# A change to a kernel

A Trainium2 kernel in Tile for eight cores. Each change is traced through the code before it is run; then its result is given, and at the end why.

## The inputs

From the reference program:

~~~python
kernel_name = 'mk_adaln_d1_jaxref_r4_cf851a'
_drawn_inputs = setup_float32
def setup_float32(seed: int=0):
    np.random.seed(seed)
    _w = jnp.asarray
    def _L0_attn_setup():
        import jax, jax.numpy as jnp
        import numpy as np
        B, SQ, H = (2, 512, 512)
        NH = 16
        HN = H // NH
        key = jax.random.key(0)
        ks = jax.random.split(key, 6)
        query = jax.random.normal(ks[0], (B, SQ, H), dtype=jnp.float32)
        k_in = jax.random.normal(ks[1], (B, SQ, H), dtype=jnp.float32)
        v_in = jax.random.normal(ks[2], (B, SQ, H), dtype=jnp.float32)
        Wqkv = jax.random.normal(ks[3], (3 * H, H), dtype=jnp.float32) * (1.0 / np.sqrt(H))
        Wproj = jax.random.normal(ks[4], (H, H), dtype=jnp.float32) * (1.0 / np.sqrt(H))
        bproj = jnp.zeros((H,), dtype=jnp.float32)
        return {'query': query, 'key': k_in, 'value': v_in, 'Wqkv': Wqkv, 'Wproj': Wproj, 'bproj': bproj}
    _L0_attn_in = _L0_attn_setup()
    def _L0_ffn_setup():
        import jax, jax.numpy as jnp
        import numpy as np
        B, S, D, H = (4, 512, 512, 2048)
        def fwht(x):
            orig_shape = x.shape
            n = orig_shape[-1]
            x = x.reshape(-1, n)
            h = 1
            while h < n:
                xb = x.reshape(-1, n // (2 * h), 2, h)
                a = xb[:, :, 0, :]
                b = xb[:, :, 1, :]
                x = jnp.stack([a + b, a - b], axis=2).reshape(-1, n)
                h *= 2
            scale = jnp.asarray(1.0 / np.sqrt(n), dtype=x.dtype)
            return (x * scale).reshape(orig_shape)
        key = jax.random.key(0)
        kx, k1, k2, k3 = jax.random.split(key, 4)
        x = jax.random.normal(kx, (B, S, D), dtype=jnp.float32)
        W1 = jax.random.normal(k1, (H, D), dtype=jnp.float32) * (1.0 / np.sqrt(D))
        W2 = jax.random.normal(k2, (D, H), dtype=jnp.float32) * (1.0 / np.sqrt(H))
        W3 = jax.random.normal(k3, (H, D), dtype=jnp.float32) * (1.0 / np.sqrt(D))
        return {'x': x, 'W1': W1, 'W2': W2, 'W3': W3}
    _L0_ffn_in = _L0_ffn_setup()
    _L0_c = _w((lambda *s: np.random.randn(*s).astype(np.float32) * 0.05)(2, 512))
    _L0_wmod = _w((lambda *s: np.random.randn(*s).astype(np.float32) * 0.05)(512, 6 * 512) * 512 ** (-0.5))
    _d = {'L0_attn_query': _L0_attn_in['query'], 'L0_attn_key': _L0_attn_in['key'], 'L0_attn_value': _L0_attn_in['value'], 'L0_attn_Wqkv': _L0_attn_in['Wqkv'], 'L0_attn_Wproj': _L0_attn_in['Wproj'], 'L0_attn_bproj': _L0_attn_in['bproj'], 'L0_ffn_W1': _L0_ffn_in['W1'], 'L0_ffn_W2': _L0_ffn_in['W2'], 'L0_ffn_W3': _L0_ffn_in['W3'], 'L0_c': _L0_c, 'L0_wmod': _L0_wmod}
    _x0 = _d['L0_attn_query']
    _d['L0_attn_query'] = jax.random.normal(jax.random.fold_in(jax.random.key(0), 1), (2, 2048, 512), dtype=_x0.dtype)
    del _x0
    return _d
def setup_float32(seed=0):
    import zlib
    import numpy as np
    out = dict(_drawn_inputs(seed))
    spreads = {'L0_attn_bproj': (0.0, 1.191)}
    factors = {'L0_attn_Wqkv': 3.951, 'L0_attn_Wproj': 3.93}
    for name, (base, spread) in spreads.items():
        noise = np.random.default_rng([zlib.crc32(name.encode()), seed]).standard_normal(out[name].shape)
        drawn = base * np.exp(spread * noise) if base else spread * noise
        out[name] = jnp.asarray(drawn.astype(out[name].dtype))
    for name, factor in factors.items():
        out[name] = (out[name] * factor).astype(out[name].dtype)
    return out
def setup_inputs():
    return {k: jnp.asarray(v).astype(jnp.bfloat16) for k, v in setup_float32(0).items()}
~~~

## The kernel

This version passes the check below. Parts that the changes do not touch are left out, as marked.

~~~python
import contextlib
import numpy as np
import ml_dtypes
import concourse.bass as bass
import concourse.tile as tile
from concourse import mybir
BF = mybir.dt.bfloat16
F32 = mybir.dt.float32
AF = mybir.ActivationFunctionType
ALU = mybir.AluOpType
ET = mybir.EngineType
GROUPS = [list(range(8))]
NORM = 1.0 / float(np.sqrt(32.0))
SHIFT = 62.0
EPS = 1e-5
PIECES = [(0, 64), (512, 64), (1024, 64), (1536, 64)]
PIECE_OF = [0, 0, 1, 1, 2, 2, 3, 3]
LAST_QC = (1, 3, 5, 7)
def input_shard_spec():
    eight = ("core_a", "core_b", "hbm")
    return {
        "L0_ffn_W1": (eight, None),
        "L0_ffn_W3": (eight, None),
        "L0_ffn_W2": (eight, None),
        "L0_attn_Wproj": (eight, None),
    }
def _hadamard(n):
    h = np.ones((1, 1), np.float32)
    while h.shape[0] < n:
        h = np.block([[h, h], [h, -h]])
    return h
def kernel(tc, ins, outs):
# ... lines 33 to 45 left out
    with contextlib.ExitStack() as st:
        const = st.enter_context(tc.sbuf_pool(name="const", bufs=1))
        work = st.enter_context(tc.sbuf_pool(name="work", bufs=2))
        ppool = st.enter_context(tc.sbuf_pool(name="ppool", bufs=2))
        psum = st.enter_context(tc.psum_pool(name="psum", bufs=1))
        pv = {}
        spool = [None, None]
        rot = [["MA", "MB"], 0]
        held = [None]
        def open_phase(name, banks):
            if spool[0] is not None:
                spool[1].close()
            spool[1] = contextlib.ExitStack()
            spool[0] = spool[1].enter_context(tc.psum_pool(name=name, bufs=1))
            rot[0] = banks
            rot[1] = 0
        slow = {}
        last = [None]
        now = [0]
        pending = {}
        def mtile(shape, dtype, name):
            banks = rot[0]
            order = [banks[(rot[1] + i) % len(banks)] for i in range(len(banks))]
            order = [t for t in order if t != held[0]]
            tag = next((t for t in order if slow.get(t, 0) <= now[0]), order[0])
            rot[1] = banks.index(tag) + 1
            last[0] = tag
            slow.pop(tag, None)
            if tag in pending:
                pending.pop(tag)()
            return (psum if tag in ("MA", "MB") else spool[0]).tile(shape, dtype, name=name, tag=tag)
        def hold():
            held[0] = last[0]
        def release():
            held[0] = None
        st.callback(lambda: spool[1].close())
        open_phase("psA", ["MA", "MC"])
        xb = [const.tile([128, 8, 512], BF, name=f"xb{i}", tag="og", bufs=2) for i in range(2)]
        wm = [const.tile([128, 4, 512], BF, name=f"wm{i}", tag="fw", bufs=2) for i in range(2)]
        wmr = const.tile([128, 4, 256], BF, name="wmr")
        call = const.tile([12, 128], BF, name="call")
        ident = const.tile([128, 128], BF, name="ident")
        had = const.tile([128, 128], BF, name="had")
        bp = const.tile([1, 512], BF, name="bp")
        xr = const.tile([128, 4, 512], BF, name="xr")
        def load_x(eng, n0, n):
            eng.dma_start(
                out=xb[n0 // 8][:, n0 % 8 : n0 % 8 + n, :],
                in_=xf[bass.ds(b_own * 2048 + 128 * n0, 128 * n), :].rearrange("(n p) d -> p n d", p=128),
            )
# ... lines 96 to 104 left out
        WT = const.tile([128, 4, 4, 96], BF, name="WT")
# ... lines 106 to 111 left out
        mhalf = const.tile([128, 4], F32, name="mhalf")
        nc.vector.memset(mhalf[:], -0.5)
        Vaug = const.tile([128, 16, 4, 33], BF, name="Vaug")
        nc.vector.memset(Vaug[:, :, :, 32:33], 1.0)
        ones = const.tile([1, 128], BF, name="ones")
        nc.vector.memset(ones[:], 1.0)
        warm = const.tile([128, 512], BF, name="warm")
        nc.vector.memset(warm[:], 0.0)
        hT = const.tile([128, 4, 2048], BF, name="hT")
        mv = const.tile([128, 16, 2], F32, name="mv")
        KT = const.tile([128, 2048], BF, name="KT")
        QT = const.tile([128, 2048], BF, name="QT")
        WR = const.tile([128, 4, 3, 128], BF, name="WR")
        sT = const.tile([128, 12], BF, name="sT")
        msc = const.tile([128, 8], F32, name="msc")
        def pe_warm(n):
            wt = psum.tile([128, 512], F32, name="wt", tag="PV")
            for _ in range(n):
                nc.tensor.matmul(wt[:], warm[:, 0:128], warm[:], start=True, stop=True)
        xns = {}
        def ln_chunk(j):
            xc = xb[j // 2][:, 4 * (j % 2) : 4 * (j % 2) + 4, :]
            xn = work.tile([128, 4, 512], BF, name="xn")
            stt = work.tile([128, 4, 6], F32, name="stt")
            ve = work.tile([128, 4], F32, name="ve")
            rs = work.tile([128, 4], F32, name="rs")
# ... lines 138 to 152 left out
        def h_chunk(j, engs):
            xn = xns.pop(j)
            for c2 in range(2):
                T = mtile([128, 2, 512], BF, "T")
# ... lines 157 to 178 left out
        def mod_own():
            th = const.tile([12, 128], F32, name="th")
            nc.scalar.activation(out=th[:], in_=call[:], func=AF.Tanh, scale=0.5)
            sl = const.tile([12, 128], F32, name="sl")
            slb = const.tile([12, 128], BF, name="slb")
# ... lines 184 to 202 left out
        def reorder_w():
            for t, eng in ((1, nc.scalar), (0, nc.gpsimd), (2, nc.scalar)):
                o = WR[:, :, t, :].rearrange("p c (i d) -> p c i d", i=4)
                i = WT[:, :, :, 32 * t : 32 * t + 32]
                if eng is nc.scalar:
                    eng.copy(o, i)
                else:
                    eng.tensor_copy(o, i)
        W13s = const.tile([128, 2, 4, 256], BF, name="W13s")
        W2s = const.tile([128, 16, 64], BF, name="W2s")
        Wps = const.tile([128, 4, 64], BF, name="Wps")
        W13 = const.tile([128, 8, 2, 4, 256], BF, name="W13")
        W2g = const.tile([128, 8, 16, 64], BF, name="W2g")
        PM = const.tile([128, 8, 512], BF, name="PM")
        pms = const.tile([128, 512], BF, name="pms")
        ga = const.tile([128, 512], F32, name="ga")
        gb = const.tile([128, 512], F32, name="gb")
        cb1 = const.tile([128, 512], F32, name="cb1")
        sb = const.tile([128, 512], F32, name="sb")
        def broadcast(dst, src, pattern="R p f -> S p R f", stream=None):
            with tc.collective(replica_groups=GROUPS, shared_outs=[dst], sems=1, stream=stream) as cc:
                inc = cc.remote_dma_broadcast_einops(dst, src, remote_sem=cc.sems[0], repeat=pattern)
                cc.wait_inc(cc.sems[0], inc, acquire=[dst])
        def weights_load():
            nc.sync.dma_start_transpose(out=W2s[:], in_=ins["L0_ffn_W2"][:, :])
# ... lines 228 to 238 left out
        W2h = const.tile([128, 16, 64], BF, name="W2h")
        had16 = [None]
        def weights_gp():
            srep = const.tile([128, 4, 2, 64], BF, name="srep")
            cur = W2s
            for s in range(4):
                h = 1 << s
                nxt = const.tile([128, 16, 64], BF if s == 3 else F32, name=f"fw{s}", tag="fw", bufs=2)
# ... lines 247 to 259 left out
        def weights_w13():
            broadcast(
                W13[:].rearrange("p r a b c -> p r (a b c)"), W13s[:].rearrange("p a b c -> p (a b c)")
            )
        def weights_pe():
            srep, cur = had16[0]
            ps_r = mtile([128, 256], F32, "ps_r")
            for k in range(4):
                nc.tensor.matmul(ps_r[:], srep[:, k, :, :], wmr[:, k, :], start=(k == 0), stop=(k == 3))
            nc.vector.tensor_copy(pms[:, 256:512], ps_r[:])
            yield ("c", 1024)
            for hh in range(2):
                ps_h = mtile([128, 8, 64], F32, "ps_h")
                nc.tensor.matmul(ps_h[:], had[:], cur[:, 8 * hh : 8 * hh + 8, :], start=True, stop=True)
                nc.vector.tensor_copy(W2h[:, 8 * hh : 8 * hh + 8, :], ps_h[:])
                yield ("c", 512)
            broadcast(PM[:], pms[:])
            broadcast(W2g[:].rearrange("p r a b -> p r (a b)"), W2h[:].rearrange("p a b -> p (a b)"))
        def weights_post():
            mods = PM[:, :, 256:512].rearrange("p (m h) f -> p m h f", h=2)
            def guard(dst, m):
                sg = work.tile([128, 512], F32, name="sg", tag="tA")
                d = dst[:].rearrange("p (h f) -> p h f", h=2)
                s_ = sg[:].rearrange("p (h f) -> p h f", h=2)
                nc.vector.tensor_scalar(s_, mods[:, m], 0.0, 0.5, op0=ALU.is_ge, op1=ALU.subtract)
                nc.vector.scalar_tensor_tensor(d, mods[:, m], -1.0, mods[:, m], op0=ALU.mult, op1=ALU.max)
                nc.vector.scalar_tensor_tensor(d, d, 0.25, s_, op0=ALU.max, op1=ALU.mult)
            guard(ga, 0)
            guard(gb, 3)
            nc.gpsimd.tensor_copy(sb[:].rearrange("p (h f) -> p h f", h=2), mods[:, 1])
            nc.gpsimd.tensor_scalar(
                cb1[:].rearrange("p (h f) -> p h f", h=2), mods[:, 2], 1.0, None, op0=ALU.add
            )
        def proj_t(t, j, dst):
            for ch in range(4):
                nc.tensor.matmul(
                    dst, WR[:, ch, t, :], hT[:, ch, 512 * j : 512 * j + 512], start=(ch == 0), stop=(ch == 3)
                )
        def k_chunk(j, dst, eng=None):
            proj_t(1, j, dst)
            if eng == "a":
                nc.scalar.copy(KT[:, 512 * j : 512 * j + 512], dst)
            else:
                nc.vector.tensor_copy(KT[:, 512 * j : 512 * j + 512], dst)
        def q_chunk(j, dst, eng=None):
            proj_t(0, j, dst)
            nc.vector.tensor_copy(QT[:, 512 * j : 512 * j + 512], dst)
        def v_chunk(j, dst, eng=None):
            for t in range(4):
                n = 4 * j + t
                for ch in range(4):
                    nc.tensor.matmul(
                        dst[:, 128 * t : 128 * t + 128],
                        hT[:, ch, 128 * n : 128 * n + 128],
                        WR[:, ch, 2, :],
                        start=(ch == 0),
                        stop=(ch == 3),
                    )
            o = Vaug[:, 4 * j : 4 * j + 4, :, 0:32]
            i = dst.rearrange("p (t h d) -> p t h d", t=4, h=4)
            if eng == "a":
                nc.scalar.copy(o, i)
            else:
                nc.vector.tensor_copy(o, i)
        hid = const.tile([128, 16, 128], BF, name="hid")
        units = [
            (qc, ktp, h) for j in range(4) for qc in range(2) for ktp in (2 * j, 2 * j + 1) for h in range(4)
        ]
        units += [(qc, ktp, h) for qc in range(2, 8) for ktp in range(8) for h in range(4)]
        NA = 32
        groups = [units[2 * i : 2 * i + 2] for i in range(NA)]
        i = 2 * NA
        while i < len(units):
            n = 3 if len(groups) % 2 == 0 else 2
            groups.append(units[i : i + n])
            i += n
        NG = len(groups)
        rstat = const.tile([128, 2, 8], F32, name="rstat")
        nc.vector.memset(rstat[:], 1.0)
        send = [const.tile([128, 8, 64], BF, name=f"send{J}") for J in range(4)]
        recv = [const.tile([128, 8, 64], BF, name=f"recv{J}") for J in range(4)]
        P_tiles = {}
        fillers = []
        events = []
        def emit_qk(g):
            us = groups[g]
            S = spool[0].tile([128, len(us), 512], F32, name="S", tag=f"S{g % 2}")
            for kk in range(2):
                for u, (qc, ktp, h) in enumerate(us):
                    kt = 2 * ktp + kk
                    nc.tensor.matmul(
                        S[:, u, 256 * kk : 256 * kk + 256],
                        KT[32 * h : 32 * h + 32, 128 * kt : 128 * kt + 128],
                        QT[32 * h : 32 * h + 32, 256 * qc : 256 * qc + 256],
                        start=True,
                        stop=True,
                    )
            P = ppool.tile([128, len(us), 512], BF, name="P", tag=f"P{g % 2}")
            nc.scalar.activation(out=P[:], in_=S[:], func=AF.Exp, scale=NORM, bias=-SHIFT)
            P_tiles[g] = P
        def emit_pv(g, between=None):
            P = P_tiles.pop(g)
            for u, (qc, ktp, h) in enumerate(groups[g]):
                if ktp == 0 and h == 0:
                    if between is not None:
                        between()
                    pv[qc] = psum.tile([128, 2, 4, 33], F32, name="PV", tag="MB" if qc == 1 else "PV")
                for kk in range(2):
                    for qb in range(2):
                        kt = 2 * ktp + kk
                        nc.tensor.matmul(
                            pv[qc][:, qb, h, :],
                            P[:, u, 256 * kk + 128 * qb : 256 * kk + 128 * qb + 128],
                            Vaug[:, kt, h, :],
                            start=(kt == 0 and h == 0 and qb == 0),
                            stop=(kt == 15 and h == 3 and qb == 1),
                            skip_group_check=True,
                        )
                if ktp == 7 and h == 3:
                    finish_pv(qc)
                    events.append((now[0] + 2, finish_qc, qc))
                    if qc in LAST_QC:
                        events.append((now[0] + 5, start_ffn, PIECE_OF[qc]))
                    if qc in (2, 4):
                        fillers.insert(0, q_filler(qc // 2 + 1))
        def start_ffn(p):
            blocked[0] = 0
            fillers.insert(0, ffn_a(p))
            fillers.append(ffn_b(p, now[0] + 8))
        norm_ctx = {}
        bad = const.tile([128, 16], BF, name="bad")
        bads = const.tile([128, 8, 16], BF, name="bads")
        flag = const.tile([1, 1], mybir.dt.int32, name="flag")
        def guard_send():
            nc.vector.tensor_scalar(bad[:, 0:8], rstat[:, 0, :], 1e30, None, op0=ALU.is_gt)
            nc.vector.tensor_scalar(bad[:, 8:16], rstat[:, 1, :], 1e-30, None, op0=ALU.is_lt)
            broadcast(bads[:], bad[:], stream="bad")
        def guard_flag():
            pb = mtile([1, 128], F32, "pb")
            nc.tensor.matmul(
                pb[:], Vaug[:, 0, 0, 32:33], bads[:].rearrange("p r f -> p (r f)"), start=True, stop=True
            )
            fm = work.tile([1, 1], F32, name="fm", bufs=1)
            nc.vector.tensor_reduce(fm[:], pb[:], axis=mybir.AxisListType.X, op=ALU.max)
            nc.vector.tensor_scalar(flag[:], fm[:], 1.0, None, op0=ALU.min)
        def exact_attention(qt):
            ctx = work.tile([128, 4, 32], BF, name="ctxs", tag="ctx")
            for h in range(4):
                r = slice(32 * h, 32 * h + 32)
                S = spool[0].tile([128, 2048], F32, name="SS", tag="SS")
                for c in range(4):
                    nc.tensor.matmul(
                        S[:, 512 * c : 512 * c + 512],
                        QT[r, 128 * qt : 128 * qt + 128],
                        KT[r, 512 * c : 512 * c + 512],
                        start=True,
                        stop=True,
                    )
                mx = work.tile([128, 1], F32, name="mx", bufs=1)
                nc.vector.tensor_reduce(mx[:], S[:], axis=mybir.AxisListType.X, op=ALU.max)
                nb = work.tile([128, 1], F32, name="nb", bufs=1)
                nc.vector.tensor_scalar(nb[:], mx[:], -NORM, None, op0=ALU.mult)
                P = const.tile([128, 2048], BF, name="Ps", tag="og", bufs=2)
                nc.scalar.activation(out=P[:], in_=S[:], func=AF.Exp, scale=NORM, bias=nb[:])
                PT = const.tile([128, 16, 128], BF, name="PTs", tag="og", bufs=2)
                for k2 in range(2):
                    tp = spool[0].tile([128, 8, 128], BF, name="tps", tag="TT")
                    for k in range(8):
                        kt = 8 * k2 + k
                        nc.tensor.transpose(tp[:, k, :], P[:, 128 * kt : 128 * kt + 128], ident[:])
                    nc.vector.tensor_copy(PT[:, 8 * k2 : 8 * k2 + 8, :], tp[:])
                p = psum.tile([128, 33], F32, name="pvs", tag="PV")
                for kt in range(16):
                    nc.tensor.matmul(p[:], PT[:, kt, :], Vaug[:, kt, h, :], start=(kt == 0), stop=(kt == 15))
                rl = work.tile([128, 1], F32, name="rls", bufs=1)
                nc.vector.reciprocal(rl[:], p[:, 32:33])
                nc.vector.tensor_scalar(ctx[:, h, :], p[:, 0:32], rl[:], None, op0=ALU.mult)
            pt = mtile([128, 128], BF, "pts")
            nc.tensor.transpose(pt[:], ctx[:].rearrange("p h d -> p (h d)"), ident[:])
            s0 = 2 * (qt % 4)
            nc.vector.tensor_copy(send[qt // 4][:, s0 : s0 + 2, :].rearrange("p s t -> p (s t)"), pt[:])
        def finish_pv(qc):
            p = pv.pop(qc)
            rl = work.tile([128, 8], F32, name="rl")
            nc.vector.reciprocal(rl[:], p[:, :, :, 32].rearrange("p a b -> p (a b)"))
            ctx = work.tile([128, 2, 4, 32], BF, name="ctx")
            nc.vector.tensor_tensor(
                ctx[:].rearrange("p a b d -> p (a b) d"),
                p[:, :, :, 0:32].rearrange("p a b d -> p (a b) d"),
                rl[:].unsqueeze(2).to_broadcast([128, 8, 32]),
                ALU.mult,
            )
            nc.vector.tensor_tensor(rstat[:, 0, :], rstat[:, 0, :], rl[:], ALU.max)
            nc.vector.tensor_tensor(rstat[:, 1, :], rstat[:, 1, :], rl[:], ALU.min)
            norm_ctx[qc] = ctx
        def finish_qc(qc):
            ctx = norm_ctx.pop(qc)
            pt = mtile([128, 256], BF, "pt")
            for qb in range(2):
                nc.tensor.transpose(
                    pt[:, 128 * qb : 128 * qb + 128], ctx[:, qb].rearrange("p h d -> p (h d)"), ident[:]
                )
            p = PIECE_OF[qc]
            nc.vector.tensor_copy(
                send[p][:, 4 * (qc % 2) : 4 * (qc % 2) + 4, :].rearrange("p s t -> p (s t)"), pt[:]
            )
            if qc in LAST_QC:
                exchange(p)
        def exchange(p):
            with tc.collective(replica_groups=GROUPS, shared_outs=[recv[p][:]], sems=1) as cc:
                inc = cc.remote_dma_broadcast_einops(
                    recv[p][:], send[p][:], remote_sem=cc.sems[0], rearrange="R p S f -> S p R f"
                )
                cc.wait_inc(cc.sems[0], inc, acquire=[recv[p][:]])
        x2s, h2s = {}, {}
        sides = []
        def ffn_a(J):
            t0 = work.tile([128, 512], F32, name="t0", tag="tA")
            x2 = work.tile([128, 512], F32, name="x2", bufs=3)
            m0 = mtile([128, 512], F32, "m0")
            for ch in range(4):
                nc.tensor.matmul(
                    m0[:],
                    recv[J][:, 2 * ch : 2 * ch + 2, :],
                    PM[:, :, 64 * ch : 64 * ch + 64],
                    start=(ch == 0),
                    stop=False,
                )
            nc.tensor.matmul(m0[:], ones[:], bp[:], start=False, stop=True)
            nc.vector.tensor_tensor(t0[:], m0[:], ga[:], ALU.mult)
            yield ("c", 2560)
            sides.append(ln2(J, t0, x2))
        def ln2(J, t0, x2):
            nc.vector.scalar_tensor_tensor(x2[:], t0[:], 2.0, xr[:, J, :], op0=ALU.mult, op1=ALU.add)
            s6 = work.tile([128, 6], F32, name="s6")
            m2 = work.tile([128, 2], F32, name="m2")
            nc.vector.bn_stats(s6[:], x2[:])
            nc.vector.bn_aggr(m2[:], s6[:])
            v2 = work.tile([128, 1], F32, name="v2")
            r2 = work.tile([128, 1], F32, name="r2")
            nc.vector.tensor_scalar(v2[:], m2[:, 1:2], EPS, None, op0=ALU.add)
            nc.gpsimd.tensor_tensor(r2[:], v2[:], mhalf[:, 0:1], ALU.pow)
            yield
            t1 = work.tile([128, 512], F32, name="t1", tag="tA")
            h2 = work.tile([128, 512], BF, name="h2", bufs=3)
            nc.vector.scalar_tensor_tensor(t1[:], x2[:], m2[:, 0:1], cb1[:], op0=ALU.subtract, op1=ALU.mult)
            nc.vector.scalar_tensor_tensor(h2[:], t1[:], r2[:], sb[:], op0=ALU.mult, op1=ALU.add)
            x2s[J], h2s[J] = x2, h2
            yield
        def ffn_b(J, slot):
            yield ("until", slot)
            x2, h2 = x2s.pop(J), h2s.pop(J)
            T = 64
            mt = mtile([128, 4, 128], BF, "mt")
            for ch in range(4):
                nc.tensor.transpose(mt[:, ch, :], h2[:, 128 * ch : 128 * ch + 128], ident[:])
            h2T = work.tile([128, 4, 128], BF, name="h2T")
            nc.vector.tensor_copy(h2T[:], mt[:])
            yield ("wait", 1)
            nq = 4
            for i in range(16 // nq):
                for w in range(2):
                    dst = mtile([128, nq, 2 * T], F32, ("mg", "mu")[w])
                    hold()
                    for q in range(nq):
                        o = nq * i + q
                        for ch in range(4):
                            nc.tensor.matmul(
                                dst[:, q, :],
                                W13[:, o // 2, w, ch, 128 * (o % 2) : 128 * (o % 2) + 128],
                                h2T[:, ch, :],
                                start=(ch == 0),
                                stop=(ch == 3),
                            )
                        if w == 1 and q == nq // 2 - 1 and mtag in pending:
                            pending.pop(mtag)()
                        if q < nq - 1:
                            yield ("c", 8 * T)
                    if w == 0:
                        mtag = held[0]
                        slow[mtag] = now[0] + 2
                        tt = work.tile([128, nq, 2 * T], F32, name="tt", tag="tt", bufs=2)
                        uu = work.tile([128, nq, 2 * T], F32, name="uu", tag="uu", bufs=2)
                        nc.scalar.activation(out=tt[:], in_=dst[:], func=AF.Tanh, scale=0.5)
                        def gate(uu=uu, tt=tt, mg=dst):
                            nc.vector.scalar_tensor_tensor(uu[:], tt[:], 1.0, mg[:], op0=ALU.add, op1=ALU.mult)
                        pending[mtag] = gate
                    else:
                        nc.vector.tensor_tensor(
                            hid[:, nq * i : nq * i + nq, :], uu[:], dst[:], ALU.mult
                        )
                    release()
                    yield ("c", 8 * T)
            yield ("wait", 1)
            t2 = work.tile([128, 512], F32, name="t2", tag="tA")
            ob = work.tile([128, 512], BF, name="ob")
            nh = 2 if J == 3 else 1
            for hf in range(nh):
                W = 512 // nh
                sl = slice(W * hf, W * hf + W)
                mo = mtile([128, W], F32, "mo")
                hold()
                for o in range(16):
                    nc.tensor.matmul(
                        mo[:],
                        hid[:, o, :],
                        W2g[:, 8 // nh * hf : 8 // nh * (hf + 1), o, :],
                        start=(o == 0),
                        stop=(o == 15),
                    )
                    if o < 15:
                        yield ("c", W)
                release()
                nc.vector.tensor_tensor(t2[:, sl], mo[:], gb[:, sl], ALU.mult)
                nc.vector.scalar_tensor_tensor(
                    ob[:, sl], t2[:, sl], 1.0 / float(np.sqrt(2048.0)), x2[:, sl], op0=ALU.mult, op1=ALU.add
                )
                g_ = const.tile([128, 8, W], BF, name="og", tag="og", bufs=2)
                broadcast(g_[:], ob[:, sl], stream=f"out{hf}")
                q0 = PIECES[J][0]
                for b in range(2):
                    (nc.sync if b == 0 or J < 3 else nc.scalar).dma_start(
                        out=out[b, q0 : q0 + 512, sl].rearrange("(R t) d -> t R d", R=8),
                        in_=g_[64 * b : 64 * b + 64, :, :],
                    )
                yield ("c", W)
        def chunk(j):
            yield from h_chunk(j, "vvvv")
            yield ("wait", 1)
            dst = mtile([128, 512], F32, "mk")
            k_chunk(j, dst[:])
            yield ("c", 2048)
            dst = mtile([128, 512], F32, "mv")
            v_chunk(j, dst[:])
            yield ("c", 2048)
        def q_filler(j):
            q_chunk(j, mtile([128, 512], F32, "mq")[:])
            yield ("c", 2048)
        with tc.manual_schedule(engines={ET.PE, ET.Activation, ET.DVE, ET.Pool}):
            credit = [0.0]
            blocked = [0]
            def dummy(cols):
                w_ = mtile([128, 512], F32, "wd")
                while cols > 0:
                    nc.tensor.matmul(w_[:], warm[:, 0:128], warm[:], start=True, stop=True)
                    cols -= 512
            def fill(slot, budget, floor=0):
                got = 0
                for sd in list(sides):
                    if next(sd, 1) is not None:
                        sides.remove(sd)
                credit[0] = min(credit[0] + budget, budget)
                while fillers and credit[0] > 0 and slot >= blocked[0]:
                    try:
                        kind, v = next(fillers[0])
                    except StopIteration:
                        fillers.pop(0)
                        continue
                    if kind == "wait":
                        blocked[0] = slot + v
                    elif kind == "until":
                        blocked[0] = v
                    else:
                        credit[0] -= v
                        got += v
                if got + 128 <= floor:
                    dummy(floor - got)
            def run_events():
                for e in sorted([e for e in events if e[0] <= now[0]], key=lambda e: e[0]):
                    events.remove(e)
                    e[1](e[2])
            def drain(gen):
                for _ in gen:
                    pass
            def weave(gen, other):
                for v in gen:
                    for o in other:
                        next(o, None)
                    yield v
                drain(other[0])
            mo_ = mod_own()
            l0 = ln_chunk(0)
            for _ in range(3):
                next(l0)
            next(mo_)
            next(l0)
            next(l0)
            pe_warm(30)
            next(mo_)
            drain(l0)
            drain(mo_)
            reorder_w()
            l1 = ln_chunk(1)
            for i, _ in enumerate(h_chunk(0, "avav")):
                if i % 2:
                    pe_warm(3 * i - 1)
                    next(l1, None)
                    next(l1, None)
            S0 = spool[0].tile([128, 2, 512], F32, name="S0", tag="S0")
            S1 = spool[0].tile([128, 2, 512], F32, name="S1", tag="S1")
            k_chunk(0, mtile([128, 512], F32, "mk")[:], "a")
            q_chunk(0, S0[:, 0, :])
            v_chunk(0, S1[:, 0, :], "a")
            weights_load()
            drain(l1)
            wg = weights_gp()
            cur = None
            for g in range(NA + 2):
                now[0] = g
                if g < NA and g % 8 == 0:
                    for f in fillers:
                        drain(f)
                    fillers.clear()
                    j = g // 8 + 1
                    if j < 3:
                        fillers.append(weave(chunk(j), [ln_chunk(j + 1), wg]))
                    elif j == 3:
                        drain(wg)
                        weights_w13()
                        fillers.append(chunk(j))
                    else:
                        fillers.append(weights_pe())
                        fillers.append(q_filler(1))
                if g < NA:
                    emit_qk(g)
                if g >= 2:
                    emit_pv(g - 2)
                run_events()
                if 2 <= g < NA:
                    fill(g, 1000)
            for f in fillers:
                drain(f)
            fillers.clear()
            open_phase("psB", ["MA", "MB"])
            for g in range(NA, NG + 2):
                now[0] = g
                if g == NA + 4:
                    weights_post()
                if g < NG:
                    emit_qk(g)
                filled = []
                def between():
                    filled.append(1)
                    fill(g, 1100, 512)
                if g >= NA + 2:
                    emit_pv(g - 2, between)
                run_events()
                if not filled and g < NG + 1:
                    fill(g, 1100, 512)
            open_phase("psC", ["MA", "MB", "X0", "X1", "X2", "X3", "X4"])
            assert [e[1] for e in sorted(events, key=lambda e: e[0])] == [finish_qc, start_ffn]
            finish_qc(7)
            guard_send()
            rest = [f for f in fillers]
            work_left = (v for f in rest for v in f)
            def run_left(cols):
                got = 0
                for kind, v in work_left:
                    now[0] += 3
                    got += v if kind == "c" else 0
                    if got > cols:
                        break
            for sd in sides:
                drain(sd)
            sides.clear()
            run_left(6000)
            drain(ffn_a(3))
            run_left(512)
            next(sides[0])
            run_left(1536)
            next(sides[0])
            run_left(1e9)
            guard_flag()
            for kind, v in ffn_b(3, 0):
                now[0] += 3
                if kind == "wait":
                    dummy(512 * 2)
        spool[1].close()
        spool[0] = None
        unsafe = nc.values_load(flag[0:1, 0:1], min_val=0, max_val=1)
        with tc.If(unsafe == 1):
            open_phase("psD", ["MA", "MB"])
            slow.clear()
            for qt in range(16):
                exact_attention(qt)
                if qt % 4 == 3:
                    exchange(qt // 4)
            for J in range(4):
                for _ in ffn_a(J):
                    pass
                for _ in sides.pop():
                    pass
                for _ in ffn_b(J, 0):
                    now[0] += 3
            spool[1].close()
            spool[1] = contextlib.ExitStack()
~~~

## The check

Each version is built for the chip and then run in the instruction-level simulator with its race detector on. The run must end, and the outputs must be finite and agree with the reference within bounds. A version can fail by a data race, a semaphore race, a deadlock, NaN or inf, wrong values, a read of memory that it has not written, or a refusal by the build. The simulator fills memory that was never written with NaN and refuses most reads of bytes that still belong to an earlier tile. Tile gives a tile its slot at its first write; tiles of one tag take their slots in the order in which the code first writes them, while other ready work may be reordered; a deadlock over slots is found when the kernel is built.

## Change 1, to the kernel above

~~~diff
--- before.py
+++ after.py
@@ -73,7 +73,7 @@
             slow.pop(tag, None)
             if tag in pending:
                 pending.pop(tag)()
-            return (psum if tag in ("MA", "MB") else spool[0]).tile(shape, dtype, name=name, tag=tag)
+            return (psum if tag == "MA" else spool[0]).tile(shape, dtype, name=name, tag=tag)
         def hold():
             held[0] = last[0]
         def release():
@@ -327,43 +327,41 @@
         ]
         units += [(qc, ktp, h) for qc in range(2, 8) for ktp in range(8) for h in range(4)]
         NA = 32
-        groups = [units[2 * i : 2 * i + 2] for i in range(NA)]
-        i = 2 * NA
-        while i < len(units):
-            n = 3 if len(groups) % 2 == 0 else 2
-            groups.append(units[i : i + n])
-            i += n
-        NG = len(groups)
+        NG = len(units) // 2
+        groups = [units[2 * i : 2 * i + 2] for i in range(NG)]
         rstat = const.tile([128, 2, 8], F32, name="rstat")
         nc.vector.memset(rstat[:], 1.0)
         send = [const.tile([128, 8, 64], BF, name=f"send{J}") for J in range(4)]
         recv = [const.tile([128, 8, 64], BF, name=f"recv{J}") for J in range(4)]
         P_tiles = {}
         fillers = []
+        urgent = []
         events = []
-        def emit_qk(g):
-            us = groups[g]
-            S = spool[0].tile([128, len(us), 512], F32, name="S", tag=f"S{g % 2}")
+        S_tiles = {}
+        def emit_qk(gs, nbuf):
+            for g in gs:
+                S_tiles[g] = spool[0].tile([128, 2, 512], F32, name="S", tag=f"S{g % nbuf}")
             for kk in range(2):
-                for u, (qc, ktp, h) in enumerate(us):
-                    kt = 2 * ktp + kk
-                    nc.tensor.matmul(
-                        S[:, u, 256 * kk : 256 * kk + 256],
-                        KT[32 * h : 32 * h + 32, 128 * kt : 128 * kt + 128],
-                        QT[32 * h : 32 * h + 32, 256 * qc : 256 * qc + 256],
-                        start=True,
-                        stop=True,
-                    )
-            P = ppool.tile([128, len(us), 512], BF, name="P", tag=f"P{g % 2}")
-            nc.scalar.activation(out=P[:], in_=S[:], func=AF.Exp, scale=NORM, bias=-SHIFT)
+                for g in gs:
+                    for u, (qc, ktp, h) in enumerate(groups[g]):
+                        kt = 2 * ktp + kk
+                        nc.tensor.matmul(
+                            S_tiles[g][:, u, 256 * kk : 256 * kk + 256],
+                            KT[32 * h : 32 * h + 32, 128 * kt : 128 * kt + 128],
+                            QT[32 * h : 32 * h + 32, 256 * qc : 256 * qc + 256],
+                            start=True,
+                            stop=True,
+                        )
+        def emit_exp(g):
+            P = ppool.tile([128, 2, 512], BF, name="P", bufs=5)
+            nc.scalar.activation(out=P[:], in_=S_tiles.pop(g)[:], func=AF.Exp, scale=NORM, bias=-SHIFT)
             P_tiles[g] = P
-        def emit_pv(g, between=None):
+        def emit_pv(g):
             P = P_tiles.pop(g)
             for u, (qc, ktp, h) in enumerate(groups[g]):
                 if ktp == 0 and h == 0:
-                    if between is not None:
-                        between()
-                    pv[qc] = psum.tile([128, 2, 4, 33], F32, name="PV", tag="MB" if qc == 1 else "PV")
+                    pool, tag = (spool[0], "MB") if qc == 1 else (psum, "PV")
+                    pv[qc] = pool.tile([128, 2, 4, 33], F32, name="PV", tag=tag)
                 for kk in range(2):
                     for qb in range(2):
                         kt = 2 * ktp + kk
@@ -377,15 +375,14 @@
                         )
                 if ktp == 7 and h == 3:
                     finish_pv(qc)
-                    events.append((now[0] + 2, finish_qc, qc))
+                    events.append((NA if qc == 1 else now[0] + 1, finish_qc, qc))
                     if qc in LAST_QC:
-                        events.append((now[0] + 5, start_ffn, PIECE_OF[qc]))
+                        events.append((now[0] + 6, start_ffn, PIECE_OF[qc]))
                     if qc in (2, 4):
-                        fillers.insert(0, q_filler(qc // 2 + 1))
+                        urgent.append(q_filler(qc // 2 + 1))
         def start_ffn(p):
-            blocked[0] = 0
-            fillers.insert(0, ffn_a(p))
-            fillers.append(ffn_b(p, now[0] + 8))
+            urgent.append(ffn_a(p))
+            fillers.append(ffn_b(p, now[0] + 6))
         norm_ctx = {}
         bad = const.tile([128, 16], BF, name="bad")
         bads = const.tile([128, 8, 16], BF, name="bads")
@@ -454,7 +451,7 @@
             norm_ctx[qc] = ctx
         def finish_qc(qc):
             ctx = norm_ctx.pop(qc)
-            pt = mtile([128, 256], BF, "pt")
+            pt = psum.tile([128, 256], BF, name="pt", tag="PV")
             for qb in range(2):
                 nc.tensor.transpose(
                     pt[:, 128 * qb : 128 * qb + 128], ctx[:, qb].rearrange("p h d -> p (h d)"), ident[:]
@@ -473,6 +470,8 @@
                 cc.wait_inc(cc.sems[0], inc, acquire=[recv[p][:]])
         x2s, h2s = {}, {}
         sides = []
+        posts = []
+        direct = [False]
         def ffn_a(J):
             t0 = work.tile([128, 512], F32, name="t0", tag="tA")
             x2 = work.tile([128, 512], F32, name="x2", bufs=3)
@@ -508,6 +507,8 @@
             yield
         def ffn_b(J, slot):
             yield ("until", slot)
+            while J not in h2s:
+                yield ("wait", 1)
             x2, h2 = x2s.pop(J), h2s.pop(J)
             T = 64
             mt = mtile([128, 4, 128], BF, "mt")
@@ -516,41 +517,40 @@
             h2T = work.tile([128, 4, 128], BF, name="h2T")
             nc.vector.tensor_copy(h2T[:], mt[:])
             yield ("wait", 1)
-            nq = 4
-            for i in range(16 // nq):
+            for i in range(8):
+                m = mtile([128, 2, 2, 128], F32, "mgu")
+                hold()
                 for w in range(2):
-                    dst = mtile([128, nq, 2 * T], F32, ("mg", "mu")[w])
-                    hold()
-                    for q in range(nq):
-                        o = nq * i + q
+                    for q in range(2):
                         for ch in range(4):
                             nc.tensor.matmul(
-                                dst[:, q, :],
-                                W13[:, o // 2, w, ch, 128 * (o % 2) : 128 * (o % 2) + 128],
+                                m[:, w, q, :],
+                                W13[:, i, w, ch, 128 * q : 128 * q + 128],
                                 h2T[:, ch, :],
                                 start=(ch == 0),
                                 stop=(ch == 3),
                             )
-                        if w == 1 and q == nq // 2 - 1 and mtag in pending:
-                            pending.pop(mtag)()
-                        if q < nq - 1:
-                            yield ("c", 8 * T)
-                    if w == 0:
-                        mtag = held[0]
-                        slow[mtag] = now[0] + 2
-                        tt = work.tile([128, nq, 2 * T], F32, name="tt", tag="tt", bufs=2)
-                        uu = work.tile([128, nq, 2 * T], F32, name="uu", tag="uu", bufs=2)
-                        nc.scalar.activation(out=tt[:], in_=dst[:], func=AF.Tanh, scale=0.5)
-                        def gate(uu=uu, tt=tt, mg=dst):
-                            nc.vector.scalar_tensor_tensor(uu[:], tt[:], 1.0, mg[:], op0=ALU.add, op1=ALU.mult)
-                        pending[mtag] = gate
-                    else:
-                        nc.vector.tensor_tensor(
-                            hid[:, nq * i : nq * i + nq, :], uu[:], dst[:], ALU.mult
-                        )
-                    release()
-                    yield ("c", 8 * T)
-            yield ("wait", 1)
+                        if w + q < 2:
+                            yield ("c", 512)
+                release()
+                tt = work.tile([128, 2, 128], F32, name="tt", bufs=2)
+                uu = work.tile([128, 2, 128], F32, name="uu", bufs=2)
+                gu = m
+                if not direct[0]:
+                    gu = work.tile([128, 2, 2, 128], F32, name="gu", bufs=2)
+                    nc.vector.tensor_copy(gu[:], m[:])
+                def post(gu=gu, tt=tt, uu=uu, i=i):
+                    nc.scalar.activation(out=tt[:], in_=gu[:, 0], func=AF.Tanh, scale=0.5)
+                    yield
+                    nc.vector.scalar_tensor_tensor(uu[:], tt[:], 1.0, gu[:, 0], op0=ALU.add, op1=ALU.mult)
+                    nc.vector.tensor_tensor(hid[:, 2 * i : 2 * i + 2, :], uu[:], gu[:, 1], ALU.mult)
+                if direct[0]:
+                    for _ in post():
+                        pass
+                else:
+                    posts.append(post())
+                yield ("c", 512)
+            yield ("wait", 3)
             t2 = work.tile([128, 512], F32, name="t2", tag="tA")
             ob = work.tile([128, 512], BF, name="ob")
             nh = 2 if J == 3 else 1
@@ -598,39 +598,48 @@
         with tc.manual_schedule(engines={ET.PE, ET.Activation, ET.DVE, ET.Pool}):
             credit = [0.0]
             blocked = [0]
+            def drain(gen):
+                for _ in gen:
+                    pass
             def dummy(cols):
                 w_ = mtile([128, 512], F32, "wd")
                 while cols > 0:
                     nc.tensor.matmul(w_[:], warm[:, 0:128], warm[:], start=True, stop=True)
                     cols -= 512
-            def fill(slot, budget, floor=0):
+            def advance(gens):
+                for sd in list(gens):
+                    if next(sd, 1) is not None:
+                        gens.remove(sd)
+            def fill(slot, budget, floor=0, mid=None):
                 got = 0
-                for sd in list(sides):
-                    if next(sd, 1) is not None:
-                        sides.remove(sd)
-                credit[0] = min(credit[0] + budget, budget)
-                while fillers and credit[0] > 0 and slot >= blocked[0]:
+                advance(sides)
+                while got < budget:
+                    if mid is not None and got >= budget // 2:
+                        mid()
+                        mid = None
+                    queue = urgent if urgent and held[0] is None else fillers
+                    if not queue or (queue is fillers and slot < blocked[0]):
+                        break
                     try:
-                        kind, v = next(fillers[0])
+                        kind, v = next(queue[0])
                     except StopIteration:
-                        fillers.pop(0)
+                        queue.pop(0)
                         continue
                     if kind == "wait":
                         blocked[0] = slot + v
                     elif kind == "until":
                         blocked[0] = v
                     else:
-                        credit[0] -= v
                         got += v
-                if got + 128 <= floor:
+                advance(sides)
+                if mid is not None:
+                    mid()
+                if got + 256 <= floor and held[0] is None:
                     dummy(floor - got)
             def run_events():
                 for e in sorted([e for e in events if e[0] <= now[0]], key=lambda e: e[0]):
                     events.remove(e)
                     e[1](e[2])
-            def drain(gen):
-                for _ in gen:
-                    pass
             def weave(gen, other):
                 for v in gen:
                     for o in other:
@@ -681,36 +690,44 @@
                         fillers.append(weights_pe())
                         fillers.append(q_filler(1))
                 if g < NA:
-                    emit_qk(g)
+                    emit_qk([g], 2)
+                    emit_exp(g)
                 if g >= 2:
                     emit_pv(g - 2)
-                run_events()
+                if g < NA:
+                    run_events()
                 if 2 <= g < NA:
                     fill(g, 1000)
             for f in fillers:
                 drain(f)
             fillers.clear()
-            open_phase("psB", ["MA", "MB"])
-            for g in range(NA, NG + 2):
+            open_phase("psB", ["MA"])
+            for g in range(NA, NG + 2, 2):
                 now[0] = g
                 if g == NA + 4:
                     weights_post()
                 if g < NG:
-                    emit_qk(g)
-                filled = []
-                def between():
-                    filled.append(1)
-                    fill(g, 1100, 512)
-                if g >= NA + 2:
-                    emit_pv(g - 2, between)
-                run_events()
-                if not filled and g < NG + 1:
-                    fill(g, 1100, 512)
-            open_phase("psC", ["MA", "MB", "X0", "X1", "X2", "X3", "X4"])
+                    emit_qk([g, g + 1], 3)
+                    emit_exp(g)
+                    ready = list(posts)
+                    advance(ready)
+                    emit_exp(g + 1)
+                    fill(g, 2048, 1024, run_events)
+                    for po in ready:
+                        drain(po)
+                        posts.remove(po)
+                if g > NA:
+                    emit_pv(g - 2)
+                    emit_pv(g - 1)
+            for po in posts:
+                drain(po)
+            posts.clear()
+            direct[0] = True
+            open_phase("psC", ["MA", "X0", "X1", "X2", "X3", "X4", "X5"])
             assert [e[1] for e in sorted(events, key=lambda e: e[0])] == [finish_qc, start_ffn]
             finish_qc(7)
             guard_send()
-            rest = [f for f in fillers]
+            rest = urgent + fillers
             work_left = (v for f in rest for v in f)
             def run_left(cols):
                 got = 0
@@ -738,7 +755,7 @@
         spool[0] = None
         unsafe = nc.values_load(flag[0:1, 0:1], min_val=0, max_val=1)
         with tc.If(unsafe == 1):
-            open_phase("psD", ["MA", "MB"])
+            open_phase("psD", ["MA", "X0"])
             slow.clear()
             for qt in range(16):
                 exact_attention(qt)
~~~

### Trace

1. Hunks in order.
- `mtile`: only tag "MA" comes from `psum`; "MB" moves to the phase pool.
- Grouping: 128 groups of two units. `emit_qk` takes a list and `nbuf` S tags; `emit_exp` is split off, with P under one tag at `bufs=5`.
- `emit_pv`: `between` is dropped, and qc 1 accumulates in the phase pool's MB.
- Events and `start_ffn`: new due times, an `urgent` queue, and no reset of `blocked`.
- `finish_qc`: `pt` moves to tag PV.
- `ffn_b`: one bank `mgu` per pair of o, an SBUF copy `gu`, deferred `posts`, a `direct` flag, a wait of 3.
- `fill`: no credit, `advance`, `mid`, and dummies only when nothing is held.
- Driver: psB steps by two groups with bank MA alone; psC and psD get new bank lists.

2. PSUM banks. `psum` has MA and PV, 2 banks. psA has S0 and S1 at 2 banks each, MC and MB: 6, total 8. psB has S0, S1, S2 at 2 each: 6, total 8. psC has X0 to X5: total 8. psD has SS (2048 fp32, 4 banks), TT 1, X0 1: total 8. Every phase fits the eight banks exactly.

3. SBUF. Formerly P0 took 2×3072 and P1 2×2048, 10240 bytes; now 5×2048 = 10240. Formerly tt and uu took 4×2048 = 8192; now tt 2×1024, uu 2×1024, gu 2×2048 = 8192. There is no growth.

4. Can PV be asked for while an accumulator lives in it? In phase A, qc 0 ends in group 27, emitted at g=29; its event is due at 30, and `finish_qc(0)` writes `pt` there, after `finish_pv(0)` has read the bank. qc 1 ends in group 31 at g=33, in MB. Its event, due at `NA`, runs inside fill at g=32 of psB, while `emit_pv(32)`, the first write of pv[2], comes at g=34. Later, qc 2 ends in group 47 at g=48, due 49; at g=50 `fill(g, 2048, 1024, run_events)` precedes `emit_pv(48)`, which opens pv[3]. qc 6 ends at g=112, runs at 114, and pv[7] opens after that fill. The tail of `fill`, `if mid is not None: mid()`, makes the call certain on each trip.

5. S slots in psB. g=32 takes S2, 33 S0, 34 S1, 35 S2; both exps of a pair are emitted before the next `emit_qk`, so the earlier owner has its last reader. The last pair, 126 and 127, takes S0 and S1. Do different row tiles now share a bank? Unit u has its own bank, and kk 0 and kk 1 of one unit use the same head. Heads 0,1 of group g and 2,3 of g+1 lie in four banks. The Trainium skill's PSUM page makes two row tiles in one bank a collision; here a slot changes head only behind the exp that frees it.

P slots: at most the two old and two new groups are alive, four of five. Phase A keeps three.

6. Does `order[0]` meet an empty list in psB, whose list is only "MA"? It would if `mtile` ran with MA held. Within a held stretch of `ffn_b`, only that generator continues among `urgent` and `fillers`: `urgent if urgent and held[0] is None else fillers`. `finish_qc` no longer calls `mtile`, and `dummy` asks for `held[0] is None`. `start_ffn` merely appends. The list is never empty.

7. A hand run of the fillers.
- g=40: `start_ffn(0)` (due 39). g=42: ffn_a(0), 2560. g=44: it ends and ln2 steps once; ffn_b blocks until 46. g=46: h2 is written, then `mt`, wait.
- g=48: i=0, four yields of 512. g=50: q_filler(2). g=52 to 64: i=1 to 7. g=66: wait 3, blocked to 69. g=70 to 76: the sixteen mo matmuls.
- g=70 also runs `start_ffn(1)`; ffn_a(1) at 78; q_filler(3) at 82; mt at 84; i=0 to 7 at 86 to 100; wait at 102.
- g=104: ffn_a(2). g=106 to 112: mo of piece 1. g=114: mt of piece 2. g=116 to 126: i=0 to 5.

QT for qc 4 is written at 50 and read at 64; for qc 6, written at 82 and read at 96. `weights_post` at 36 precedes the first read of `ga` at 42.

8. Can mo read hid before a deferred post writes it? The post of i=7 (piece 0) is appended in g=64. At g=66 it is taken in `ready`, its tanh is emitted, and it is drained after the fill, where hid is written; mo starts at 70. Were the wait of 3 met in the fill that appended the post, at g, the next fill at g+2 would still be blocked and the post would drain there. Either way the write comes first in code. In piece 1 the wait is set at 102 and mo starts at 106.

gu has two buffers: a fill of four yields appends at most one post, the previous one is drained after that fill, and the one before is already drained. tt and uu are written and read within a single trip. Nothing demands a third slot.

9. MA itself: `gu` copies m on VectorE before the next `mgu` writes. Each `start=(ch == 0)` clears bits of the bank but not data, and each group of four closes before the next opens, so the three finished quarters survive. Index check: o = 2i+q gives W13[:, i, w, ch, 128q:], as before.

10. Transition to psC. At g=128 there is no fill; `emit_pv(127)` leaves events 129 and 134, so the assert sees finish_qc then start_ffn. posts (i=5) are drained before `direct[0] = True`; held is None; urgent is empty, so ffn_b(2) has h2 and cannot spin in `while J not in h2s`. `run_left(6000)` does i=6, i=7 (4096) and four mo yields (6144), holding one bank; `ffn_a(3)` gets another of the seven.

In direct mode ScalarE reads m[:, 0]; each VectorE instruction has one PSUM input (tt and uu are SBUF), as the PSUM page requires. hid is written before mo is emitted.

11. J=3: two `next(sides[0])` calls set h2s[3] before ffn_b(3); its waits call `dummy` with nothing held. In psD, ffn_a's side is popped and drained before ffn_b; MA and X0 suffice, since one is held at most.

12. Phase A's fill without credit overshoots more often, yet every filler is drained at g%8==0 before the next K, V or Q is read. tA: t0 is read in ln2's first step before t1 is written, and t2 is written and read after mo; two buffers serve. Bodies of h_chunk, ln_chunk, mod_own, weights_gp and weights_load are partly left out; the diff does not touch them. Collectives keep one order on all cores, as every core runs the same program.

13. Weighing. No step ended in a fault. The riskiest new access is the mo read of hid behind deferred posts; `yield ("wait", 3)` with a step of two, plus `drain(po)` in the intervening trip, closes it. Next is `pt` in PV, closed by `mid` preceding `emit_pv`. The forecast is a pass.

Verdict before the run: it passes the check (chance of passing: 86 in 100).

### Result

The version passed the check.

## Why change 1 passed

A near version deadlocked:

~~~text
concourse.bass_interp.DeadlockException: Deadlock detected!
Tile pt_1181 (needed by I-1182, InstMatmult from kernel.py::456) is waiting for a slot of tag 'PV' of pool 'psum' (bufs=1); all of that tag's slots are held by PV_1140.
If the tiles on a line above must be live at the same time, raise bufs= for their tag or give some of them another tag.
Core 0, ins I-1183, InstMatmult from kernel.py::456 deadlocked waiting for instruction I-1182, InstMatmult from kernel.py::456 to start in instruction I-1183
Core 0, ins I-1184, InstTensorCopy from kernel.py::460 deadlocked waiting for instruction I-1183, InstMatmult from kernel.py::456 to complete in instruction I-1184
[cut]
~~~

From that version to this one:

~~~diff
--- before.py
+++ after.py
@@ -376,5 +376,5 @@
                 if ktp == 7 and h == 3:
                     finish_pv(qc)
-                    events.append((now[0] + 2, finish_qc, qc))
+                    events.append((NA if qc == 1 else now[0] + 1, finish_qc, qc))
                     if qc in LAST_QC:
                         events.append((now[0] + 6, start_ffn, PIECE_OF[qc]))
@@ -695,5 +695,6 @@
                 if g >= 2:
                     emit_pv(g - 2)
-                run_events()
+                if g < NA:
+                    run_events()
                 if 2 <= g < NA:
                     fill(g, 1000)
~~~

The weak place is tag PV, one slot shared by `pv[qc]` and now by `pt`. A slot is freed only when its tile's last access has run (for an accumulator here, its last reader), so each `finish_qc` must be emitted while no accumulator is open in that slot.

For qc 2 to 6 the order holds: the event runs in `fill(g, 2048, 1024, run_events)`, which stands before `emit_pv(g - 2)`. For qc 1 it hangs on the due time. Its last group, 31, is emitted at g=33. With `NA if qc == 1` the event is due at 32, and `if g < NA:` keeps it out of the first loop's tail. It therefore runs in the g=32 trip of psB, where `if g > NA:` skips `emit_pv`; `pv[2]` opens only at g=34.

The near version's `now[0] + 2` makes it due at 35. The g=34 fill leaves it, `emit_pv(32)` opens `pv[2]`, and g=36 asks for `pt` while qc 2 accumulates until g=48. The message shows this: `pt_1181` waits for 'PV' (bufs=1), held by `PV_1140`; by the code that is `pv[2]`, the only accumulator then open in that slot. The rule comes from the message and the code. With +2 the later pieces would still be safe: qc 2 due at 50 runs before `emit_pv(48)`.

On a chip. No chip run of this version is shown, and a pass in the simulator leaves that open.

The trace in hindsight. The forecast was right, by the true cause. Step 4 decided it: it placed `finish_qc(1)` "inside fill at g=32 of psB", before pv[2] at g=34, and checked qc 2 and qc 6 in the same way. Its recounted trips agree: group 27 at g=29, group 47 at g=48, qc 6 at g=112. The bank and byte totals of steps 2 and 3 and the filler run of step 7 also agree. One clause of step 12 is inexact: the fillers queued at g=24 meet no later `g % 8 == 0` drain, since `g < NA` bars g=32. The `fill` calls of the first loop finish them by g=27, still before `emit_qk` reads QT for qc 2 at g=32 of psB. Step 12 set the partly left-out bodies aside as untouched by the diff. The pass settles the doubt about `pt` in PV when the kernel is built, and the one about mo reading hid in this simulator.

To carry over. When a short-lived tile is moved onto the single-slot tag of a long accumulator, find for every use, above all at a loop or phase change, the trip in which it is emitted and the trip in which the next accumulator is first written; a due time one trip later can deadlock.
